# A change to a kernel

A Trainium2 kernel in raw Bass. Each change is traced through the code before it is run; then its result is given, and at the end why.

## The inputs

From the reference program:

~~~python
kernel_name = 'mk_decoder_preln_d2_seqx_r8_6fa470'
~~~

The reference program's inputs, by name, type and shape:

~~~text
x: float32 [16, 64, 128]
ctx_768: float32 [16, 64, 96]
mask_BxS2_bk0: bool [16, 64]
L0_attn_qkv_kernel: float32 [128, 384]
L0_attn_qkv_bias: float32 [1, 384]
L0_xattn_Wq: float32 [128, 128]
L0_xattn_bq: float32 [128]
L0_xattn_Wk: float32 [96, 128]
L0_xattn_bk: float32 [128]
L0_xattn_Wv: float32 [96, 128]
L0_xattn_bv: float32 [128]
L0_ffn_gate_w: float32 [8, 128]
L0_ffn_w1: float32 [8, 128, 128]
L0_ffn_b1: float32 [8, 128]
L0_ffn_w2: float32 [8, 128, 128]
L0_ffn_b2: float32 [8, 128]
L0_ffn_w3: float32 [8, 128, 128]
L0_ffn_b3: float32 [8, 128]
L0_ffn_sw1: float32 [128, 128]
L0_ffn_sb1: float32 [128]
L0_ffn_sw2: float32 [128, 128]
L0_ffn_sb2: float32 [128]
L0_ffn_sw3: float32 [128, 128]
L0_ffn_sb3: float32 [128]
L1_attn_A: float32 [32, 32]
L1_attn_B: float32 [32, 128]
L1_attn_C: float32 [128, 32]
L1_attn_gamma: float32 [128]
L1_attn_beta: float32 [128]
L1_xattn_W_q: float32 [128, 512]
L1_xattn_W_k: float32 [96, 512]
L1_xattn_W_v: float32 [96, 512]
L1_xattn_W_o: float32 [512, 128]
L1_xattn_b_o: float32 [128]
L1_ffn_Wg: float32 [128, 8]
L1_ffn_W1: float32 [8, 128, 256]
L1_ffn_W2: float32 [8, 256, 128]
~~~

## The kernel

This version passes the check below. Parts that the changes do not touch are left out, as marked.

~~~python
import concourse.bass as bass
from concourse import mybir
from contextlib import ExitStack
def decoder_kernel(nc: bass.Bass, w, out):
    fp32 = mybir.dt.float32
    bf16 = mybir.dt.bfloat16
    int32 = mybir.dt.int32
    uint8 = mybir.dt.uint8
    ALU = mybir.AluOpType
    ACT = mybir.ActivationFunctionType
    AX = mybir.AxisListType
    B, S, D = w["x"].shape
    DC = w["ctx_768"].shape[2]
    P = 128
    NT = B * S // P
    N = B * S
    HALF = N // 2
    EPS = 1e-5
    CH, HD = 16, 8
    GT = S // CH
    NPAIR = S // (2 * GT)
    VW = 2 * HD + 1
    VN = 2 * VW
    ATTN_SCALE = 1.0 / (2.0 * D) ** 0.5
# ... lines 25 to 27 left out
    NHP = H1 // 2
# ... lines 29 to 31 left out
    CAP = N // E1
    NS = 32
    BQ = P // NS
    ROUNDS = 6
    CLAMP = 1.0e6
    BITS, STEP = 30, 2
    NC = 2 ** STEP - 1
    HT = NT // 2
    HB = B // 2
    ctx = ExitStack()
    with ctx:
        def sb(name, shape, dt=fp32):
            return ctx.enter_context(nc.sbuf_tensor(name, shape, dt))
        def sem(name):
            return ctx.enter_context(nc.semaphore(name))
        def per_row(ap, n):
            return ap.unsqueeze(2).broadcast_to([ap.shape[0], ap.shape[1], n])
        def per_col(ap, n):
            return ap.unsqueeze(1).broadcast_to([ap.shape[0], n, ap.shape[1]])
        bank = [ctx.enter_context(nc.psum_tensor(f"bank{i}", [P, 512], fp32)) for i in range(8)]
        X = sb("X", [P, NT, D])
        XN = sb("XN", [P, NT, D])
        XT = sb("XT", [P, N])
# ... lines 55 to 57 left out
        CTX = sb("CTX", [P, NT, DC])
        CTXT = sb("CTXT", [DC, N])
        ident = sb("ident", [P, P])
        perm = sb("perm", [P, P], bf16)
        causal = sb("causal", [P, NPAIR, S], bf16)
# ... lines 63 to 80 left out
        BT = sb("BT", [P, NS])
        CT = sb("CT", [P, BQ, D])
# ... lines 83 to 95 left out
        KH = Wb[:, 0:N].rearrange("p (c n t) -> p n c t", c=CH, t=GT)
        VH = Wb[:, N:2 * N].rearrange("p (c n t) -> p n c t", c=CH, t=GT)
        QA = Wb[:, 2 * N:4 * N].rearrange("p (n g a) -> p n g a", g=2, a=S)
# ... lines 99 to 101 left out
        CTXTM = maskf[0:DC, :]
        QKVT = sb("QKVT", [P, 3, N])
        big = sb("big", [P, 16 * N])
        VD = big[:, 0:2 * N].rearrange("p (n r a) -> p n r a", r=2, a=S)
        KB = big[:, 8 * N:].rearrange("p (a n k) -> p a n k", a=NPAIR, k=S)
# ... lines 107 to 110 left out
        QH = V2[:, :, :].rearrange("p c s -> p (c s)").rearrange("p (c n t) -> p n c t", c=CH, t=GT)
        VB = B * NPAIR * VW
        VP = VB
# ... lines 114 to 117 left out
        OT = sb("OT", [P, N])
# ... lines 119 to 122 left out
        PTs = sb("PTs", [P, 2, 512])
# ... lines 124 to 149 left out
        ST = sb("ST", [P, 2, 2, S])
        GA = QKVT[:, 2, :].rearrange("p (t d) -> p t d", d=D)
        GB = XN[:, :, :]
        nanm = QKVT[:, 1, :].bitcast(int32).rearrange("p (t d) -> p t d", d=D)
        qkv_d = [nc.dram_tensor(f"{name}_scratch", [P, N], fp32).ap() for name in ("q", "k", "v")]
        o_d = nc.dram_tensor("o_scratch", [2, P, HALF], fp32).ap()
        def pair_of(name):
            return [sem(f"{name}_a"), sem(f"{name}_b")]
# ... lines 158 to 176 left out
        c_misc = sem("c_misc")
        v_step = sem("v_step")
# ... lines 179 to 207 left out
        vb_act = sem("vb_act")
# ... lines 209 to 213 left out
        a_trc = sem("a_trc")
        a_pv = sem("a_pv")
        a_norm = sem("a_norm")
# ... lines 217 to 264 left out
        r_psum = sem("r_psum")
        r_sub = sem("r_sub")
        r_exp = sem("r_exp")
        r_hit = sem("r_hit")
        r_cnt = sem("r_cnt")
        r_eq = sem("r_eq")
        r_pre = sem("r_pre")
        m_up = sem("m_up")
        m_gelu = sem("m_gelu")
        m_down = sem("m_down")
        m_ys = sem("m_ys")
        m_done = sem("m_done")
        st_out = sem("st_out")
        block = ctx.enter_context(nc.Block())
        def half(h):
            return slice(h * HALF, (h + 1) * HALF)
        def tiles(h):
            return slice(h * HT, (h + 1) * HT)
        def kv_bank(j):
            return 2 + j % 4 if j < 8 else j % 4
        SEARCH = BITS // STEP
        @block.sync
        def _(sp):
            def tokens(ap):
                return ap.rearrange("b s d -> (b s) d").rearrange("(t p) d -> p t d", p=P)
            for h in range(2):
                sp.dma_start(X[:, tiles(h), :], tokens(w["x"])[:, tiles(h), :]).then_inc(ld_x[h], 16)
            sp.dma_start(Wqkv[:, :], w["L0_attn_qkv_kernel"]).then_inc(ld_qkv, 16)
            sp.dma_start(vecs[0:3, :].rearrange("s (c e) -> s c e", e=HD),
                         w["L0_attn_qkv_bias"].rearrange("o (c s e) -> (o s) c e", s=3, e=HD)).then_inc(ld_vecs, 16)
            for row, name in ((3, "L0_xattn_bq"), (4, "L0_xattn_bk"), (13, "L0_ffn_sb1"), (22, "L0_ffn_sb3")):
                sp.dma_start(vecs[row:row + 1, :], w[name].unsqueeze(0)).then_inc(ld_vecs, 16)
            for row, name in ((5, "L0_ffn_b1"), (14, "L0_ffn_b3"), (23, "L0_ffn_gate_w")):
                sp.dma_start(vecs[row:row + 8, :], w[name]).then_inc(ld_vecs, 16)
            sp.dma_start(CTX[:, :, :], tokens(w["ctx_768"])).then_inc(ld_ctx, 16)
            sp.dma_start(Wk0[:, :], w["L0_xattn_Wk"]).then_inc(ld_x0, 16)
            sp.dma_start(Wv0[:, :], w["L0_xattn_Wv"]).then_inc(ld_x0, 16)
            sp.dma_start(Wq0[:, :], w["L0_xattn_Wq"]).then_inc(ld_x0, 16)
            def by_head(s):
                return qkv_d[s].rearrange("(c e) (h x) -> e h c x", e=HD, x=S).rearrange("e h c x -> (e h) c x")
            for s, copied, stored in ((1, k_copied, st_k), (0, q_copied, st_q), (2, v_copied, st_v)):
                sp.wait_ge(copied, 2)
                sp.dma_start(qkv_d[s], QKVT[:, s, :]).then_inc(stored, 16)
            for s, stored, dst, loaded in ((1, st_k, Wb[:, 0:N], ld_kh),
                                           (0, st_q, V2[:, :, :].rearrange("p c s -> p (c s)"), ld_qh),
                                           (2, st_v, Wb[:, N:2 * N], ld_vh)):
                sp.wait_ge(stored, 16)
                sp.dma_start(dst.rearrange("p (c x) -> p c x", x=S), by_head(s)).then_inc(loaded, 16)
            for h in range(2):
                sp.wait_ge(o_act[h], 1)
# ... lines 315 to 332 left out
        def _(pool):
# ... lines 334 to 336 left out
            nc.gpsimd.affine_select(out=ident[:, :], in_=ident[:, :], compare_op=ALU.not_equal, fill=1.0, base=0,
                                    pattern=[[-1, P]], channel_multiplier=1).then_inc(c_ident, 1)
            nc.gpsimd.memset(Apow[:, 0, 0, :], 0.0).then_inc(c_azero, 1)
            nc.gpsimd.memset(att[:, 0:VP], 0.0).then_inc(c_fill, 1)
            nc.gpsimd.memset(CT[:, :, :], 0.0).then_inc(c_fill, 1)
            nc.gpsimd.memset(causal[:, :, :], 0.0).then_inc(c_fill, 1)
            pool.wait_ge(xn_ready[1], HT)
            pool.dma_start(bv0[:, :], w["L0_xattn_bv"].partition_broadcast(P)).then_inc(ld_bv, 16)
            pool.dma_start(masku[:, :], w["mask_BxS2_bk0"].rearrange("b s -> (b s)").partition_broadcast(P)
                           ).then_inc(ld_mask, 16)
            nc.gpsimd.memset(trib[:, :], 1.0).then_inc(c_fill, 1)
            nc.gpsimd.iota(jconst[:, :, :], pattern=[[1, NC], [0, E1]], base=1, channel_multiplier=0).then_inc(c_misc, 1)
            nc.gpsimd.memset(onesb[:, :], 1.0).then_inc(c_misc, 1)
            pool.wait_ge(c_ident, 1)
            nc.gpsimd.tensor_copy(perm[:, :].rearrange("k (g c t) -> k g c t", g=2, c=CH),
                                  ident[:, :].rearrange("k (g t c) -> k g c t", g=2, c=CH)).then_inc(c_misc, 1)
            for e in range(E0):
                nc.gpsimd.memset(em8[:, :, e], float(e - E0)).then_inc(c_misc, 1)
            nc.gpsimd.memset(comb[:, :, E0], 1.0).then_inc(c_misc, 1)
            pool.wait_ge(c_fill, 4)
            for g2 in range(2):
                pool.wait_ge(c_misc, 4 + E0 + g2)
                part = causal[g2 * S:(g2 + 1) * S, :, :]
                nc.gpsimd.affine_select(out=part, in_=part, compare_op=ALU.is_ge, fill=-1.0e38, base=0,
                                        pattern=[[0, NPAIR], [-1, S]], channel_multiplier=1).then_inc(c_misc, 1)
            pool.wait_ge(c_misc, 4 + E0 + 2)
            nc.gpsimd.affine_select(out=trib[:, :], in_=trib[:, :], compare_op=ALU.is_gt, fill=0.0, base=0,
                                    pattern=[[1, P]], channel_multiplier=-1).then_inc(c_misc, 1)
            for p2 in range(2):
                pool.wait_ge(c_misc, 4 + E0 + 3 + p2)
                nc.gpsimd.memset(Vb[p2 * S:(p2 + 1) * S, :, :, p2, 2 * HD], 1.0).then_inc(c_misc, 1)
            pool.wait_ge(c_misc, 4 + E0 + 2 + 1 + 2)
            pool.wait_ge(c_heads, 1)
            pool.wait_ge(ld_kh, 16)
            nc.gpsimd.tensor_scalar(KB[:, NPAIR - 1, :, :].rearrange("p n (c t) -> p n c t", t=GT), KH,
                                    pairs[:, NPAIR - 1:NPAIR], None, ALU.mult).then_inc(kb_pool, 1)
            pool.wait_ge(kb_pool, 1)
            pool.wait_ge(ld_vh, 16)
            nc.gpsimd.tensor_copy(VD[:, :, 0, :].rearrange("p n (c t) -> p n c t", t=GT), VH).then_inc(vd_pool, 1)
            pool.wait_ge(vd_pool, 1)
            for dst, name, one in ((W1a, "L0_ffn_w1", "L0_ffn_sw1"), (W3a, "L0_ffn_w3", "L0_ffn_sw3"),
                                   (W2a, "L0_ffn_w2", "L0_ffn_sw2")):
                pool.dma_start(dst[:, 0:E0, :], w[name].rearrange("e d f -> d e f")).then_inc(ld_f0, 16)
                pool.dma_start(dst[:, E0, :], w[one]).then_inc(ld_f0, 16)
            pool.dma_start(b2a[0:E0, :], w["L0_ffn_b2"]).then_inc(ld_f0, 16)
            pool.dma_start(b2a[E0:E0 + 1, :], w["L0_ffn_sb2"].unsqueeze(0)).then_inc(ld_f0, 16)
# ... lines 383 to 385 left out
            pool.dma_start(Wo1[:, :, :], w["L1_xattn_W_o"].rearrange("(h p) d -> p h d", p=P)).then_inc(ld_x1, 16)
            for dst, name in ((gamma, "L1_attn_gamma"), (beta, "L1_attn_beta"), (bo, "L1_xattn_b_o")):
                pool.dma_start(dst[:, :], w[name].partition_broadcast(P)).then_inc(ld_rows, 16)
            pool.dma_start(Wg[:, :], w["L1_ffn_Wg"]).then_inc(ld_rows, 16)
            for h in range(2):
# ... lines 391 to 409 left out
        C_MISC = 4 + E0 + 2 + 1 + 2
        @block.tensor
        def _(pe):
            mm = nc.tensor.matmul
            def transpose_xn(n, h, b):
                pe.wait_ge(xn_ready[h], HT * (n + 1))
                if n == 2 and h == 1:
                    pe.wait_ge(g_combc[0], 1)
                if n == 3 and h == 0:
                    pe.wait_ge(g_combc[1], 1)
                for t in range(HT):
                    last = nc.tensor.transpose(bank[b][:, t * P:(t + 1) * P], XN[:, h * HT + t, :], ident[:, :])
                last.then_inc(xt_psum[h], 1)
            pe.wait_ge(c_ident, 1)
            pe.wait_ge(ld_vecs, 128)
            nc.tensor.transpose(bank[4][:, 0:31], vecs[:, :], ident[0:31, 0:31]).then_inc(prep_psum, 1)
            pe.wait_ge(c_wp, 1)
            pe.wait_ge(prep_act, 1)
            for h in range(2):
                transpose_xn(0, h, h)
                pe.wait_ge(xt_ready[h], 1)
                for i, s in enumerate((1, 0, 2)):
                    mm(bank[2 + 3 * h + i][:, :], Wp[:, s, :], XT[:, half(h)], start=True, stop=True
                       ).then_inc(p_psum[h], 1)
            pe.wait_ge(ld_ctx, 16)
            for h in range(2):
                pe.wait_ge(xt_ready[h], 1)
                for t in range(HT):
                    last = nc.tensor.transpose(bank[h][0:DC, t * P:(t + 1) * P], CTX[:, HT * h + t, :], ident[:, :])
                last.then_inc(prep_psum, 1)
            pe.wait_ge(ld_ssm, 144)
            pe.wait_ge(k_copied, 1)
            nc.tensor.transpose(bank[2][:, 0:NS], Bn[:, :], ident[0:NS, 0:NS])
            nc.tensor.transpose(bank[2][:, NS:NS + P], Cn[:, :, :].rearrange("p q n -> p (q n)"), ident[:, :])
            nc.tensor.transpose(bank[2][:, NS + P:NS + 2 * P], Apow[:, 0, 0, :], ident[:, :]).then_inc(prep_psum, 1)
            pe.wait_ge(ld_x0, 48)
            pe.wait_ge(prep_act, 3)
            for h in range(2):
                mm(bank[h][:, :], Wk0[:, :], CTXT[:, half(h)], start=True, stop=True).then_inc(prep_psum, 1)
            pe.wait_ge(q_copied, 2)
            pe.wait_ge(v_copied, 2)
            for h in range(2):
                for t in range(HT):
                    last = mm(bank[6 + h][:, t * P:(t + 1) * P], CTXT[:, (HT * h + t) * P:(HT * h + t + 1) * P],
                              Wv0[:, :], start=True, stop=True)
                last.then_inc(v0_psum, 1)
            def transpose_values(g):
                if g == 0:
                    pe.wait_ge(vd_pool, 1)
                    pe.wait_ge(vd_act, 1)
                if g == 2:
                    pe.wait_ge(v0_ready, 2)
                for i in range(4):
                    last = nc.tensor.transpose(bank[4 + g][:, i * P:(i + 1) * P],
                                               VD[:, 4 * g + i, :, :].rearrange("p r a -> p (r a)"), ident[:, :])
                last.then_inc(v2_psum, 1)
            def scores(n):
                if n == 0:
                    pe.wait_ge(c_misc, C_MISC)
                    pe.wait_ge(prep_act, 5)
                    pe.wait_ge(pow_ready, 1)
                if n >= 3:
                    pe.wait_ge(a_sub, n - 2)
                dst = bank[n % 3]
                mm(dst[:, :], perm[:, :], causal[:, :, :].rearrange("p a (t c) -> p a c t", c=CH), start=True,
                   stop=False)
                if n == 0:
                    pe.wait_ge(kb_dve, 4)
                    pe.wait_ge(kb_act, 3)
                    pe.wait_ge(kb_pool, 1)
                    pe.wait_ge(qa_dve, 2)
                mm(dst[:, :], QA[:, n, :, :].rearrange("p g a -> p (g a)"), KB[:, :, n, :], start=False, stop=True).then_inc(a_scores, 1)
            def transpose_probs(n):
                pe.wait_ge(a_exp, n + 1)
                if n == 1:
                    pe.wait_ge(vb_act, 2)
                if n >= 2:
                    pe.wait_ge(a_trc, n - 1)
                for p4 in range(4):
                    last = nc.tensor.transpose(bank[3 + n % 2][:, p4 * P:(p4 + 1) * P],
                                               Es[:, n % 3, p4 * P:(p4 + 1) * P], ident[:, :])
                last.then_inc(a_tr, 1)
            def weigh_values(n):
                pe.wait_ge(a_trc, n + 1)
                if n == 0:
                    pe.wait_ge(vb_act, 4)
                    pe.wait_ge(vb_dve, 4)
                if n >= 1:
                    pe.wait_ge(a_norm, n)
                for p4 in range(4):
                    first = (4 * n + p4) * 2 * VW
                    last = mm(bank[5][:, p4 * VN:(p4 + 1) * VN],
                              PTs[:, n % 2, p4 * P:(p4 + 1) * P], att[:, first:first + VN], start=True, stop=True)
                last.then_inc(a_pv, 1)
            def outputs_by_feature(h):
                pe.wait_ge(a_norm, HB * (h + 1))
                if h == 0:
                    pe.wait_ge(pow_ready, ROUNDS)
                for pair in range(NPAIR):
                    last = nc.tensor.transpose(bank[(6, 0)[h] + pair // 4][0:S, (pair % 4) * P:(pair % 4 + 1) * P],
                                               Opos[:, h, pair, :, :].rearrange("p e b -> p (e b)"), ident[:, :])
                    if pair % 4 == 3:
                        last.then_inc(o_psum[h], 1)
            def power(r):
                pe.wait_ge(pow_ready, r)
                if r == 1:
                    pe.wait_ge(vb_dve, 4)
                mm(bank[7][:, 0:P], Apow[:, r - 1, 1, :], Apow[:, r - 1, 0, :], start=True, stop=True)
                mm(bank[7][:, P:2 * P], Apow[:, r - 1, 0, :], Apow[:, r - 1, 1, :], start=True, stop=True
                   ).then_inc(pow_psum, 1)
            def outputs_by_token(h):
                pe.wait_ge(ld_o[h], 16)
                if h == 0:
                    pe.wait_ge(o_act[0], 1)
                else:
                    pe.wait_ge(b_added[0], 1)
                for t in range(HT):
                    last = nc.tensor.transpose(bank[6][:, t * P:(t + 1) * P],
                                               OT[:, (h * HT + t) * P:(h * HT + t + 1) * P], ident[:, :])
                last.then_inc(x_psum[h], 1)
            def cross0_q(h):
                pe.wait_ge(xt_ready[h], 2)
                mm(bank[6][:, :], Wq0[:, :], XT[:, half(h)], start=True, stop=True).then_inc(b_q[h], 1)
            def cross0_scores(h):
                pe.wait_ge(b_qc[h], 1)
                pe.wait_ge(prep_act, 5)
                for i in range(HB):
                    u, o, r, b = i // 4, (i // 2) % 2, i % 2, h * HB + i
                    last = mm(bank[6][o * S:(o + 1) * S, (2 * u + r) * S:(2 * u + r + 1) * S],
                              Q0T[:, b * S:(b + 1) * S], K0T[:, b * S:(b + 1) * S], start=True, stop=True)
                last.then_inc(b_scores[h], 1)
            def cross0_transpose(h):
                pe.wait_ge(b_prob[h], 1)
                for u in range(2):
                    last = nc.tensor.transpose(bank[6][:, u * P:(u + 1) * P],
                                               E0s[:, h * HALF + u * P:h * HALF + (u + 1) * P], ident[:, :])
                last.then_inc(b_tr[h], 1)
            def cross0_values(h):
                pe.wait_ge(b_trc[h], 1)
                pe.wait_ge(v0_ready, 2)
                for i in range(HB):
                    u, o, r, t = i // 4, (i // 2) % 2, i % 2, i // 2
                    first = h * HALF + 2 * P + u * P + o * S
                    last = mm(bank[6][r * S:(r + 1) * S, t * P:(t + 1) * P], E0s[r * S:(r + 1) * S, first:first + S],
                              V0[r * S:(r + 1) * S, h * HT + t, :], start=True, stop=True)
                last.then_inc(b_pv[h], 1)
            def gate(h):
                pe.wait_ge(xt_ready[h], 3)
                for t in range(HT):
                    tt = h * HT + t
                    last = mm(bank[7][:, t * E0:(t + 1) * E0], XT[:, tt * P:(tt + 1) * P], cols[:, 23:31],
                              start=True, stop=True)
                last.then_inc(g_psum[h], 1)
            def gate_transpose(h):
                pe.wait_ge(g_comb[h], 1)
                for t in range(HT):
                    last = nc.tensor.transpose(bank[7][0:E0 + 1, t * P:(t + 1) * P], comb[:, h * HT + t, :],
                                               ident[:, :])
                last.then_inc(g_combt[h], 1)
            def up0_first(h, e):
                i = (E0 + 1) * h + e
                if i == 0:
                    pe.wait_ge(ld_f0, 128)
                    pe.wait_ge(o_act[1], 1)
                    pe.wait_ge(o_dve[1], 1)
                    pe.wait_ge(kv_ready, 8)
                if e == 0:
                    pe.wait_ge(xt_ready[h], 3)
                if i >= 2:
                    pe.wait_ge(f_silu, i - 1)
                mm(bank[i % 2][:, :], W1a[:, e, :], XT[:, half(h)], start=True, stop=True).then_inc(f_h1, 1)
            def up0_third(h, e):
                i = (E0 + 1) * h + e
                if i >= 2:
                    pe.wait_ge(f_h, i - 1)
                mm(bank[2 + i % 2][:, :], W3a[:, e, :], XT[:, half(h)], start=True, stop=True).then_inc(f_h3, 1)
            def up0(h, e):
                up0_first(h, e)
                up0_third(h, e)
# ... lines 589 to 618 left out
            def inject(h):
                pe.wait_ge(xt_ready[h], 4)
                for q in range(BQ):
                    first = h * HALF + q * 2 * S
                    last = mm(bank[7][q * NS:(q + 1) * NS, 0:2 * S], BT[:, :], XT[:, first:first + 2 * S],
                              start=True, stop=False, skip_group_check=True)
                last.then_inc(s_psum[h], 1)
            def widen(h, r):
                k = 2 ** r
                pe.wait_ge(s_state[h], r + 1)
                dst = bank[7][:, 0:2 * S].rearrange("p (b s) -> p b s", s=S)[:, :, k:S]
                mm(dst, Apow[:, r, 1, :], ST[:, h, :, 0:S - k], start=False, stop=(r == ROUNDS - 1),
                   skip_group_check=True).then_inc(s_psum[h], 1)
            def read_out(h):
                pe.wait_ge(s_state[h], ROUNDS + 1)
                if h == 1:
                    pe.wait_ge(s_gelu[0], 1)
                mm(bank[6][:, :], ST[:, h, :, :].rearrange("p b s -> p (b s)"),
                   CT[:, :, :].rearrange("p q d -> p (q d)"), start=True, stop=True).then_inc(s_y[h], 1)
            def queries1(h, i):
                if i == 0:
                    pe.wait_ge(xt_ready[h], 5)
                    pe.wait_ge(f_part, 2 * (E0 + 1))
                if i >= 2:
                    pe.wait_ge(c_qc[h], i - 1)
                mm(bank[4 + 2 * h + i % 2][:, :], Wq1[:, i * P:(i + 1) * P], XT[:, half(h)], start=True, stop=True
                   ).then_inc(c_q[h], 1)
# ... lines 646 to 662 left out
            def transpose_probs1(t):
                pe.wait_ge(c_prob, t + 1)
                if t >= 1:
                    pe.wait_ge(c_trc, t)
                for hp in range(NHP):
                    last = nc.tensor.transpose(bank[2][:, hp * P:(hp + 1) * P],
                                               Es[:, t % 3, hp * P:(hp + 1) * P], ident[:, :])
                last.then_inc(c_tr, 1)
# ... lines 671 to 683 left out
            def project_out(t):
                pe.wait_ge(c_otc, 2 * t + 2)
                if t >= 1:
                    pe.wait_ge(c_added, t)
                for hp in range(NHP):
                    last = mm(bank[5][:, 0:D], OTs[:, t % 2, hp, :], Wo1[:, hp, :],
                              start=(hp == 0), stop=(hp == NHP - 1))
                last.then_inc(c_wo, 1)
            def up1(e, f, h):
                i = 4 * e + 2 * h + f
                if e == 0 and f == 0:
                    pe.wait_ge(xt_ready[h], 6)
                if i == 0:
                    pe.wait_ge(c_otc, 2 * NT)
                    pe.wait_ge(ld_f1, 16 * (1 + E1))
                if i >= 4:
                    pe.wait_ge(m_gelu, i - 3)
                mm(bank[i % 4][:, :], W1b[:, e, f * P:(f + 1) * P], XT[:, half(h)], start=True, stop=True
                   ).then_inc(m_up, 1)
            def down1(e, h):
                pe.wait_ge(m_gelu, 4 * e + 2 * h + 2)
                if e == 0:
                    pe.wait_ge(c_added, NT)
                else:
                    pe.wait_ge(m_ys, 2 * (e - 1) + h + 1)
                for t in range(HT):
                    tile = slice((HT * h + t) * P, (HT * h + t + 1) * P)
                    for f in range(F1):
                        last = mm(bank[4 + h][:, t * P:(t + 1) * P], hid[:, e % 2, f, tile], W2b[:, e, f, :],
                                  start=(f == 0), stop=(f == F1 - 1))
                last.then_inc(m_down, 1)
            def route(h):
                pe.wait_ge(xt_ready[h], 6)
                for t in range(HT):
                    tt = HT * h + t
                    last = mm(bank[7][:, tt * E1:(tt + 1) * E1], XT[:, tt * P:(tt + 1) * P], Wg[:, :],
                              start=True, stop=True)
                last.then_inc(r_psum, 1)
            def count(i):
                pe.wait_ge(r_hit, i + 1)
                mm(bank[6][:, 0:NC * E1 * NT], onesb[:, :], hit[:, :, :].rearrange("p a t -> p (a t)"),
                   start=True, stop=True).then_inc(r_cnt, 1)
            def count_next(rounds):
                i = next(rounds, None)
                if i is not None:
                    count(i)
                if i == SEARCH:
                    prefix()
            def prefix():
                pe.wait_ge(r_eq, 1)
                mm(bank[7][:, 0:NT * E1], trib[:, :], eqb[:, :, :].rearrange("p t e -> p (t e)"),
                   start=True, stop=False, skip_group_check=True)
                for t in range(NT - 1):
                    last = mm(bank[7][:, (t + 1) * E1:NT * E1], onesb[:, :], per_col(eqb[:, t, :], NT - 1 - t),
                              start=False, stop=(t == NT - 2), skip_group_check=True)
                last.then_inc(r_pre, 1)
# ... lines 740 to 866 left out
        def _(act):
            AF = nc.scalar.activation
            def copy_xt(n, h, b):
                act.wait_ge(xt_psum[h], n + 1)
                AF(XT[:, half(h)], bank[b][:, :], ACT.Copy).then_inc(xt_ready[h], 1)
            act.wait_ge(c_azero, 1)
            for q in range(BQ):
# ... lines 874 to 878 left out
            AF(Wp[:, :, :].rearrange("d s (c e) -> d c s e", e=HD),
               Wqkv[:, :].rearrange("d (c s e) -> d c s e", s=3, e=HD), ACT.Copy).then_inc(c_wp, 1)
            act.wait_ge(prep_psum, 1)
            AF(cols[:, :], bank[4][:, 0:31], ACT.Copy).then_inc(prep_act, 1)
            copy_xt(0, 0, 0)
            act.wait_ge(prep_act, 1)
            def by_head(bank_i):
                return bank[bank_i][:, :].rearrange("p (n h t) -> p n h t", h=CH, t=GT)
            def head_rows(s, h):
                return QKVT[:, s, :].rearrange("p (h n t) -> p n h t", h=CH, t=GT)[:, h * HB:(h + 1) * HB, :, :]
            act.wait_ge(p_psum[0], 1)
            AF(head_rows(1, 0), by_head(2), ACT.Identity, bias=cols[:, 1:2]).then_inc(k_copied, 1)
# ... lines 891 to 897 left out
            for h in range(2):
                act.wait_ge(prep_psum, 2 + h)
                AF(CTXT[:, half(h)], bank[h][0:DC, :], ACT.Copy).then_inc(prep_act, 1)
            act.wait_ge(prep_psum, 4)
            act.wait_ge(c_fill, 4)
            AF(BT[:, :], bank[2][:, 0:NS], ACT.Copy)
            for q in range(BQ):
                rows = slice(q * NS, (q + 1) * NS)
                AF(CT[rows, q, :], bank[2][rows, NS:NS + P], ACT.Copy)
            AF(Apow[:, 0, 1, :], bank[2][:, NS + P:NS + 2 * P], ACT.Copy).then_inc(pow_ready, 1)
            for h in range(2):
                act.wait_ge(prep_psum, 5 + h)
# ... lines 910 to 912 left out
            for a in range(4, 7):
                AF(KB[:, a, :, :].rearrange("p n (c t) -> p n c t", t=GT), KH, ACT.Copy, scale=pairs[:, a:a + 1]
                   ).then_inc(kb_act, 1)
            act.wait_ge(ld_vh, 16)
            AF(VD[:, :, 1, :].rearrange("p n (c t) -> p n c t", t=GT), VH, ACT.Copy).then_inc(vd_act, 1)
            def value_blocks(g):
                act.wait_ge(v2_psum, g + 1)
                act.wait_ge(c_misc, C_MISC)
                for r in range(2):
                    rows = slice(r * S, (r + 1) * S)
                    for g2 in range(2):
                        last = AF(Vb[rows, 4 * g:4 * g + 4, :, r, g2 * HD:(g2 + 1) * HD],
                                  bank[4 + g][rows, :].rearrange("p (n e q r g) -> p n q r g e", n=4, e=HD, r=2, g=2
                                                                 )[:, :, :, r, g2, :], ACT.Copy)
                    last.then_inc(vb_act, 1)
            def power(r):
                act.wait_ge(pow_psum, r)
                AF(Apow[:, r, :, :], bank[7][:, 0:2 * P].rearrange("p (a n) -> p a n", a=2), ACT.Copy
                   ).then_inc(pow_ready, 1)
            def exponentials(n):
                act.wait_ge(a_sub, n + 1)
                AF(Es[:, n % 3, :], Es[:, n % 3, :], ACT.Exp, scale=ATTN_SCALE).then_inc(a_exp, 1)
            def copy_probs(n):
                act.wait_ge(a_tr, n + 1)
                if n >= 2:
                    act.wait_ge(a_pv, n - 1)
                AF(PTs[:, n % 2, :], bank[3 + n % 2][:, :], ACT.Copy).then_inc(a_trc, 1)
            def outputs_by_feature(h):
                act.wait_ge(o_psum[h], 1)
                if h == 1:
                    act.wait_ge(st_o[0], 16)
                AF(OT2[:, :, 0:S // 2].rearrange("p c (q g t) -> p q g c t", q=4, g=2)[:, :, 0, :, :],
                   bank[(6, 0)[h]][0:S, :].rearrange("p (q g c t) -> p q g c t", q=4, g=2, c=CH)[:, :, 0, :, :], ACT.Copy)
                AF(OT2[:, :, 0:S // 2].rearrange("p c (q g t) -> p q g c t", q=4, g=2)[:, :, 1, :, :],
                   bank[(6, 0)[h]][0:S, :].rearrange("p (q g c t) -> p q g c t", q=4, g=2, c=CH)[:, :, 1, :, :], ACT.Copy
                   ).then_inc(o_act[h], 1)
            def cross0_q(h):
                act.wait_ge(b_q[h], 1)
                AF(Q0T[:, half(h)], bank[6][:, :], ACT.Identity, bias=cols[:, 3:4]).then_inc(b_qc[h], 1)
            def cross0_exp(h):
                act.wait_ge(b_sub[h], 1)
                e = E0s[:, h * HALF:h * HALF + 2 * P]
                AF(e, e, ACT.Exp, scale=XATTN0_SCALE).then_inc(b_exp[h], 1)
            def cross0_copy(h):
                act.wait_ge(b_tr[h], 1)
                AF(E0s[:, h * HALF + 2 * P:(h + 1) * HALF], bank[6][:, 0:2 * P], ACT.Copy).then_inc(b_trc[h], 1)
            def gate_exp(h):
                act.wait_ge(g_sub[h], 1)
                AF(rt[:, 1, tiles(h), :], rt[:, 1, tiles(h), :], ACT.Exp).then_inc(g_exp[h], 1)
            def gate_copy(h):
                act.wait_ge(g_combt[h], 1)
                AF(combT[:, half(h)], bank[7][0:E0 + 1, :], ACT.Copy).then_inc(g_combc[h], 1)
            def silu(h, e):
                i = (E0 + 1) * h + e
                act.wait_ge(f_h1, i + 1)
                if i >= 1:
                    act.wait_ge(f_h, i)
                AF(sil0[:, :], bank[i % 2][:, :], ACT.Silu, bias=cols[:, 5 + e:6 + e]).then_inc(f_silu, 1)
            def weigh0(h, e):
                i = (E0 + 1) * h + e
                act.wait_ge(f_out, i + 1)
                act.wait_ge(g_comb[h], 1)
                if i >= 2:
                    act.wait_ge(f_acc, i - 1)
                for t in range(HT):
                    tt = HT * h + t
                    last = AF(part0[:, i % 2, t, :], bank[4 + i % 2][:, t * P:(t + 1) * P], ACT.Copy,
                              scale=comb[:, tt, e:e + 1])
                last.then_inc(f_part, 1)
            def keys_values1(j):
                h, i = j // 8, (j % 8) // 2
                act.wait_ge(kv_psum, j + 1)
                dst = K1T[:, i, half(h)] if j % 2 == 0 else V1[:, HT * h + i, :]
                AF(dst, bank[kv_bank(j)][:, :], ACT.Copy).then_inc(kv_ready, 1)
            def gelu_states(h):
                act.wait_ge(s_y[h], 1)
                AF(GA[:, tiles(h), :], bank[6][:, :].rearrange("p (t d) -> p t d", d=D), ACT.Gelu
                   ).then_inc(s_gelu[h], 1)
            def queries1(h, i):
                act.wait_ge(c_q[h], i + 1)
                AF(Q1T[:, i, half(h)], bank[4 + 2 * h + i % 2][:, :], ACT.Copy).then_inc(c_qc[h], 1)
            def exponentials1(t):
                act.wait_ge(c_sub, t + 1)
                AF(Es[:, t % 3, :], Es[:, t % 3, :], ACT.Exp, scale=XATTN1_SCALE).then_inc(c_exp, 1)
            def copy_probs1(t):
                act.wait_ge(c_tr, t + 1)
                if t >= 2:
                    act.wait_ge(c_pv, t - 1)
                AF(PTs[:, t % 2, :], bank[2][:, :], ACT.Copy).then_inc(c_trc, 1)
            def copy_values1(t):
                act.wait_ge(c_pv, t + 1)
                if t >= 2:
                    act.wait_ge(c_wo, t - 1)
                for b2 in range(2):
                    AF(OTs[:, t % 2, :, b2 * S:(b2 + 1) * S],
                       bank[3 + b2][:, 0:NHP * S].rearrange("p (h n) -> p h n", n=S), ACT.Copy).then_inc(c_otc, 1)
            def gelu(e, f, h):
                i = 4 * e + 2 * h + f
                act.wait_ge(m_up, i + 1)
                if e >= 2:
                    act.wait_ge(m_down, 2 * (e - 2) + h + 1)
                AF(hid[:, e % 2, f, half(h)], bank[i % 4][:, :], ACT.Gelu).then_inc(m_gelu, 1)
            def copy_ys(e, h):
                act.wait_ge(m_down, 2 * e + h + 1)
                AF(ys[:, e, tiles(h), :], bank[4 + h][:, :].rearrange("p (t d) -> p t d", d=D), ACT.Copy
                   ).then_inc(m_ys, 1)
# ... lines 1019 to 1110 left out
        def _(dve):
            V = nc.vector
            steps = [0]
            def then(ins):
                steps[0] += 1
                ins.then_inc(v_step, 1)
                dve.wait_ge(v_step, steps[0])
            def moments(src, h):
                for t in range(h * HT, (h + 1) * HT):
                    last = V.bn_stats(stats[:, t, :], src[:, t, :])
                then(last)
                for t in range(h * HT, (h + 1) * HT):
                    last = V.bn_aggr(mv[:, t, :], stats[:, t, :])
                then(last)
            def root_guess(h):
                r, var, bits = rs[:, 0, tiles(h)], rs[:, 1, tiles(h)], rs[:, 4, tiles(h)]
                then(V.tensor_scalar(var, mv[:, tiles(h), 1], EPS, None, ALU.add))
                then(V.tensor_scalar(bits.bitcast(int32), var.bitcast(int32), 1, None, ALU.logical_shift_right))
                then(V.tensor_tensor(r.bitcast(int32), magic[:, :], bits.bitcast(int32), ALU.subtract))
            def root_third(h):
                r, var, y2, p = (rs[:, i, tiles(h)] for i in range(4))
                then(V.tensor_tensor(y2, r, r, ALU.mult))
                then(V.tensor_tensor(y2, y2, var, ALU.mult))
                then(V.tensor_scalar(p, y2, 0.375, -1.25, ALU.mult, ALU.add))
                then(V.tensor_tensor(p, p, y2, ALU.mult))
                then(V.scalar_tensor_tensor(r, p, 1.875, r, ALU.add, ALU.mult))
            def root_second(h):
                r, var, y2, p = (rs[:, i, tiles(h)] for i in range(4))
                then(V.tensor_tensor(y2, r, r, ALU.mult))
                then(V.scalar_tensor_tensor(p, y2, -0.5, var, ALU.mult, ALU.mult))
                then(V.scalar_tensor_tensor(r, p, 1.5, r, ALU.add, ALU.mult))
            def root(h):
                root_guess(h)
                root_third(h)
                root_second(h)
            def ln_moments(n, h):
                if n == 3:
                    dve.wait_ge(f_acc, (E0 + 1) * (h + 1))
                moments(X, h)
            def ln_apply(n, h):
                if n >= 1:
                    dve.wait_ge(xt_ready[h], n)
                for t in range(h * HT, (h + 1) * HT):
                    V.tensor_scalar(XN[:, t, :], X[:, t, :], mv[:, t, 0:1], rs[:, 0, t:t + 1], ALU.subtract, ALU.mult
                                    ).then_inc(xn_ready[h], 1)
            def layernorm(n, h):
                ln_moments(n, h)
                root(h)
                ln_apply(n, h)
            def less_max(logits, cut, sub_done):
                then(V.tensor_reduce(rv[:, 0, cut], logits, AX.X, ALU.max))
                V.tensor_tensor(rt[:, 1, cut, :], logits, per_row(rv[:, 0, cut], E0), ALU.subtract).then_inc(sub_done, 1)
            def over_sum(cut, exp_done):
                dve.wait_ge(exp_done, 1)
                then(V.tensor_reduce(rv[:, 1, cut], rt[:, 1, cut, :], AX.X, ALU.add))
                then(V.reciprocal(rv[:, 2, cut], rv[:, 1, cut]))
                then(V.tensor_tensor(rt[:, 0, cut, :], rt[:, 1, cut, :], per_row(rv[:, 2, cut], E0), ALU.mult))
            def first_max(src, one_hot, cut):
                then(V.tensor_reduce(rv[:, 3, cut], src, AX.X, ALU.max))
                then(V.tensor_tensor(rt[:, 2, cut, :], src, per_row(rv[:, 3, cut], E0), ALU.is_equal))
                then(V.tensor_tensor(rt[:, 2, cut, :], rt[:, 2, cut, :], em8[:, cut, :], ALU.mult))
                then(V.tensor_reduce(rv[:, 4, cut], rt[:, 2, cut, :], AX.X, ALU.min))
                then(V.tensor_tensor(one_hot, em8[:, cut, :], per_row(rv[:, 4, cut], E0), ALU.is_equal))
# ... lines 1174 to 1181 left out
            for h in range(2):
                dve.wait_ge(prep_act, 1)
                dve.wait_ge(p_psum[h], 2)
                V.tensor_scalar(QKVT[:, 0, :].rearrange("p (h n t) -> p n h t", h=CH, t=GT)[:, h * HB:(h + 1) * HB, :, :],
                                bank[3 + 3 * h][:, :].rearrange("p (n h t) -> p n h t", h=CH, t=GT),
                                cols[:, 0:1], None, ALU.add).then_inc(q_copied, 1)
            def mask_context():
                dve.wait_ge(ld_mask, 16)
                V.tensor_copy(maskf[:, :], masku[:, :]).then_inc(mask_ready, 1)
                dve.wait_ge(mask_ready, 1)
                V.tensor_scalar(maskrow[:, :], maskf[0:1, :], 1.0, 2.0 ** 127, ALU.subtract, ALU.mult
                                ).then_inc(mask_ready, 1)
                dve.wait_ge(mask_ready, 2)
                dve.wait_ge(prep_act, 3)
                V.tensor_tensor(CTXTM, CTXT[:, :], CTXTM, ALU.mult).then_inc(mask_ready, 1)
# ... lines 1197 to 1204 left out
            for a in range(4):
                V.tensor_scalar(KB[:, a, :, :].rearrange("p n (c t) -> p n c t", t=GT), KH, pairs[:, a:a + 1], None,
                                ALU.mult).then_inc(kb_dve, 1)
            dve.wait_ge(ld_qh, 16)
            for g2 in range(2):
                V.tensor_scalar(QA[:, :, g2, :].rearrange("p n (c t) -> p n c t", t=GT), QH, evens[:, g2:g2 + 1], None,
                                ALU.mult).then_inc(qa_dve, 1)
            def value_blocks(g):
                dve.wait_ge(v2_psum, g + 1)
                dve.wait_ge(c_misc, C_MISC)
                for r in range(2):
                    rows = slice(r * S, (r + 1) * S)
                    for g2 in range(2):
                        last = V.tensor_copy(Vb[rows, 4 * g:4 * g + 4, :, r, g2 * HD:(g2 + 1) * HD],
                                             bank[4 + g][rows, :].rearrange("p (n e q r g) -> p n q r g e", n=4, e=HD, r=2,
                                                                            g=2)[:, :, :, r, g2, :])
                    last.then_inc(vb_dve, 1)
            def normalise(n):
                dve.wait_ge(a_pv, n + 1)
                o = bank[5][:, 0:4 * VN].rearrange("p (q v) -> p q v", q=4)[:, :, 0:2 * VW]
                o = o.rearrange("p q (r v) -> p q r v", r=2)
                then(V.reciprocal(rO[:, n, :].rearrange("p (q r) -> p q r", r=2), o[:, :, :, 2 * HD]))
                inv = rO[:, n, :].rearrange("p (q r) -> p q r", r=2)
                for g2 in range(2):
                    rows = slice(g2 * S, (g2 + 1) * S)
                    last = V.tensor_tensor(
                        Opos[rows, n // HB, :, :, n % HB].rearrange("p (q r) e -> p q r e", r=2),
                        o[rows, :, :, g2 * HD:(g2 + 1) * HD],
                        inv[rows, :, :].unsqueeze(3).broadcast_to([S, 4, 2, HD]), ALU.mult)
                last.then_inc(a_norm, 1)
            def subtract_max(n):
                dve.wait_ge(a_scores, n + 1)
                s = bank[n % 3][:, :].rearrange("p (a s) -> p a s", s=S)
                then(V.tensor_reduce(mx0[:, n, :], s, AX.X, ALU.max))
                if n >= 3:
                    dve.wait_ge(a_tr, n - 2)
                V.tensor_tensor(Es[:, n % 3, :].rearrange("p (a s) -> p a s", s=S), s, per_row(mx0[:, n, :], S),
                                ALU.subtract).then_inc(a_sub, 1)
            def outputs_by_feature(h):
                dve.wait_ge(o_psum[h], 2)
                if h == 1:
                    dve.wait_ge(st_o[0], 16)
                for g2 in range(2):
                    last = V.tensor_copy(
                        OT2[:, :, S // 2:S].rearrange("p c (q g t) -> p q g c t", q=4, g=2)[:, :, g2, :, :],
                        bank[(7, 1)[h]][0:S, :].rearrange("p (q g c t) -> p q g c t", q=4, g=2, c=CH)[:, :, g2, :, :])
                last.then_inc(o_dve[h], 1)
            def add_attention(h):
                dve.wait_ge(x_psum[h], 1)
                then(V.tensor_tensor(X[:, tiles(h), :], bank[6][:, :].rearrange("p (t d) -> p t d", d=D),
                                     X[:, tiles(h), :], ALU.add))
            def cross0_sub(h):
                dve.wait_ge(b_scores[h], 1)
                s = bank[6][:, 0:2 * P].rearrange("p (a s) -> p a s", s=S)
                e = E0s[:, h * HALF:h * HALF + 2 * P].rearrange("p (a s) -> p a s", s=S)
                then(V.tensor_reduce(sm[:, NT + h, 0, 0:4], s, AX.X, ALU.max))
                V.tensor_tensor(e, s, per_row(sm[:, NT + h, 0, 0:4], S), ALU.subtract).then_inc(b_sub[h], 1)
            def cross0_prob(h):
                dve.wait_ge(b_exp[h], 1)
                e = E0s[:, h * HALF:h * HALF + 2 * P].rearrange("p (a s) -> p a s", s=S)
                then(V.tensor_reduce(sm[:, NT + h, 1, 0:4], e, AX.X, ALU.add))
                then(V.reciprocal(sm[:, NT + h, 2, 0:4], sm[:, NT + h, 1, 0:4]))
                V.tensor_tensor(e, e, per_row(sm[:, NT + h, 2, 0:4], S), ALU.mult).then_inc(b_prob[h], 1)
            def cross0_add(h):
                dve.wait_ge(b_pv[h], 1)
                V.tensor_tensor(X[:, tiles(h), :], bank[6][:, :].rearrange("p (t d) -> p t d", d=D),
                                X[:, tiles(h), :], ALU.add).then_inc(b_added[h], 1)
                dve.wait_ge(b_added[h], 1)
            def gate_sub(h):
                dve.wait_ge(g_psum[h], 1)
                less_max(bank[7][:, 0:HT * E0].rearrange("p (t e) -> p t e", e=E0), tiles(h), g_sub[h])
            def gate_first(h):
                cut = tiles(h)
                over_sum(cut, g_exp[h])
                first_max(rt[:, 0, cut, :], rt[:, 3, cut, :], cut)
            def gate_second(h):
                cut = tiles(h)
                then(V.scalar_tensor_tensor(rt[:, 4, cut, :], rt[:, 3, cut, :], -2.0, rt[:, 0, cut, :], ALU.mult, ALU.add))
                first_max(rt[:, 4, cut, :], rt[:, 5, cut, :], cut)
                then(V.tensor_tensor(rt[:, 3, cut, :], rt[:, 3, cut, :], rt[:, 5, cut, :], ALU.add))
                V.tensor_tensor(comb[:, cut, 0:E0], rt[:, 3, cut, :], rt[:, 0, cut, :], ALU.mult).then_inc(g_comb[h], 1)
                dve.wait_ge(g_comb[h], 1)
            def gate0(h, e):
                i = (E0 + 1) * h + e
                dve.wait_ge(f_silu, i + 1)
                dve.wait_ge(f_h3, i + 1)
                if i >= 2:
                    dve.wait_ge(f_out, i - 1)
                V.scalar_tensor_tensor(hid0[:, i % 2, :], bank[2 + i % 2][:, :], cols[:, 14 + e:15 + e],
                                       sil0[:, :], ALU.add, ALU.mult).then_inc(f_h, 1)
            def state(h, r):
                dve.wait_ge(s_psum[h], r + 1)
                V.tensor_copy(ST[:, h, :, :], bank[7][:, 0:2 * S].rearrange("p (b s) -> p b s", s=S)
                              ).then_inc(s_state[h], 1)
            def states_moments(h):
                dve.wait_ge(s_gelu[h], 1)
                moments(GA, h)
            def states_apply(h):
                for t in range(h * HT, (h + 1) * HT):
                    last = V.tensor_scalar(GB[:, t, :], GA[:, t, :], mv[:, t, 0:1], rs[:, 0, t:t + 1], ALU.subtract,
                                           ALU.mult)
                then(last)
            def norm_states(h):
                states_moments(h)
                root(h)
                states_apply(h)
            def affine_states(h):
                cut = tiles(h)
                dve.wait_ge(ld_rows, 64)
                then(V.tensor_tensor(GB[:, cut, :], GB[:, cut, :], per_col(gamma[:, :], HT), ALU.mult))
                then(V.tensor_tensor(GB[:, cut, :], GB[:, cut, :], per_col(beta[:, :], HT), ALU.add))
# ... lines 1316 to 1330 left out
            def subtract_max1(t):
                dve.wait_ge(c_scores, t + 1)
                s = bank[t % 2][:, :].rearrange("p (a s) -> p a s", s=S)
                then(V.tensor_reduce(sm[:, t, 0, :], s, AX.X, ALU.max))
                if t >= 3:
                    dve.wait_ge(c_tr, t - 2)
                V.tensor_tensor(Es[:, t % 3, :].rearrange("p (a s) -> p a s", s=S), s,
                                per_row(sm[:, t, 0, :], S), ALU.subtract).then_inc(c_sub, 1)
            def probs1(t):
                dve.wait_ge(c_exp, t + 1)
                e = Es[:, t % 3, :].rearrange("p (a s) -> p a s", s=S)
                then(V.tensor_reduce(sm[:, t, 1, :], e, AX.X, ALU.add))
                V.reciprocal(sm[:, t, 2, :], sm[:, t, 1, :]).then_inc(c_sum, 1)
            def add1(t):
                dve.wait_ge(bo_added, t // HT + 1)
                dve.wait_ge(c_wo, t + 1)
                V.tensor_tensor(X[:, t, :], bank[5][:, 0:D], X[:, t, :], ALU.add).then_inc(c_added, 1)
                if t % HT == HT - 1:
                    dve.wait_ge(c_added, t + 1)
            def search_bits():
                dve.wait_ge(c_misc, C_MISC)
                for i in range(SEARCH):
                    last = V.tensor_scalar(jshift[:, i, :], jconst[:, :, :].rearrange("p j e -> p (j e)"),
                                           BITS - STEP * (i + 1), None, ALU.logical_shift_left)
                then(last)
# ... lines 1356 to 1404 left out
            def add_expert(e):
                for t in range(NT):
                    if t % HT == 0:
                        dve.wait_ge(m_ys, 2 * e + t // HT + 1)
                    last = V.scalar_tensor_tensor(X[:, t, :], ys[:, e, t, :], rt[:, 9, t, e:e + 1], X[:, t, :],
                                                  ALU.mult, ALU.add)
                    if e == E1 - 1:
                        last.then_inc(m_done, 1)
                if e < E1 - 1:
                    then(last)
# ... lines 1415 to 1550 left out
_NAMES = ["x", "ctx_768", "mask_BxS2_bk0", "L0_attn_qkv_kernel", "L0_attn_qkv_bias", "L0_xattn_Wq", "L0_xattn_bq",
# ... lines 1552 to 1556 left out
def kernel(**inputs):
# ... lines 1558 to 1563 left out
    for name in _NAMES:
        a = np.ascontiguousarray(inputs[name])
        arrays[f"in_{name}"] = a
        w[name] = nc.dram_tensor(f"in_{name}", a.shape, _mybir.dt.from_np(a.dtype), kind="ExternalInput").ap()
    out = nc.dram_tensor("out", arrays["in_x"].shape, _mybir.dt.float32, kind="ExternalOutput").ap()
# ... lines 1569 to 1572 left out
~~~

## The check

Each version is built for the chip and then run in the instruction-level simulator with its race detector on. The run must end, and the outputs must be finite and agree with the reference within bounds. A version can fail by a data race, a semaphore race, a deadlock, NaN or inf, wrong values, a read of memory that it has not written, or a refusal by the build. The simulator fills memory that was never written with NaN and refuses most reads of bytes that still belong to an earlier tile.

## Change 1, to the kernel above

~~~diff
--- before.py
+++ after.py
@@ -280,6 +280,8 @@
             return slice(h * HALF, (h + 1) * HALF)
         def tiles(h):
             return slice(h * HT, (h + 1) * HT)
+        def pv(n):
+            return bank[5][:, n % 3 * 4 * VN:(n % 3 + 1) * 4 * VN]
         def kv_bank(j):
             return 2 + j % 4 if j < 8 else j % 4
         SEARCH = BITS // STEP
@@ -356,9 +358,9 @@
             pool.wait_ge(c_fill, 4)
             for g2 in range(2):
                 pool.wait_ge(c_misc, 4 + E0 + g2)
-                part = causal[g2 * S:(g2 + 1) * S, :, :]
+                part = causal[g2 * S:(g2 + 1) * S, :, :].rearrange("p a (c t) -> p a c t", t=GT)
                 nc.gpsimd.affine_select(out=part, in_=part, compare_op=ALU.is_ge, fill=-1.0e38, base=0,
-                                        pattern=[[0, NPAIR], [-1, S]], channel_multiplier=1).then_inc(c_misc, 1)
+                                        pattern=[[0, NPAIR], [-1, CH], [-CH, GT]], channel_multiplier=1).then_inc(c_misc, 1)
             pool.wait_ge(c_misc, 4 + E0 + 2)
             nc.gpsimd.affine_select(out=trib[:, :], in_=trib[:, :], compare_op=ALU.is_gt, fill=0.0, base=0,
                                     pattern=[[1, P]], channel_multiplier=-1).then_inc(c_misc, 1)
@@ -471,8 +473,7 @@
                 if n >= 3:
                     pe.wait_ge(a_sub, n - 2)
                 dst = bank[n % 3]
-                mm(dst[:, :], perm[:, :], causal[:, :, :].rearrange("p a (t c) -> p a c t", c=CH), start=True,
-                   stop=False)
+                mm(dst[:, :], perm[:, :], causal[:, :, :].rearrange("p a k -> p (a k)"), start=True, stop=False)
                 if n == 0:
                     pe.wait_ge(kb_dve, 4)
                     pe.wait_ge(kb_act, 3)
@@ -494,11 +495,11 @@
                 if n == 0:
                     pe.wait_ge(vb_act, 4)
                     pe.wait_ge(vb_dve, 4)
-                if n >= 1:
-                    pe.wait_ge(a_norm, n)
+                if n >= 3:
+                    pe.wait_ge(a_norm, n - 2)
                 for p4 in range(4):
                     first = (4 * n + p4) * 2 * VW
-                    last = mm(bank[5][:, p4 * VN:(p4 + 1) * VN],
+                    last = mm(pv(n)[:, p4 * VN:(p4 + 1) * VN],
                               PTs[:, n % 2, p4 * P:(p4 + 1) * P], att[:, first:first + VN], start=True, stop=True)
                 last.then_inc(a_pv, 1)
             def outputs_by_feature(h):
@@ -1221,7 +1222,7 @@
                     last.then_inc(vb_dve, 1)
             def normalise(n):
                 dve.wait_ge(a_pv, n + 1)
-                o = bank[5][:, 0:4 * VN].rearrange("p (q v) -> p q v", q=4)[:, :, 0:2 * VW]
+                o = pv(n).rearrange("p (q v) -> p q v", q=4)[:, :, 0:2 * VW]
                 o = o.rearrange("p q (r v) -> p q r v", r=2)
                 then(V.reciprocal(rO[:, n, :].rearrange("p (q r) -> p q r", r=2), o[:, :, :, 2 * HD]))
                 inv = rO[:, n, :].rearrange("p (q r) -> p q r", r=2)
~~~

### Trace

1. The diff, hunk by hunk.
   - `pv(n)`: new helper giving columns `n % 3 * 4 * VN` onward, 4*VN wide, of `bank[5]`.
   - gpsimd `causal` fill: `part` becomes a (c t) view with pattern `[[0, NPAIR], [-1, CH], [-CH, GT]]`; `c_misc` is still incremented once per half.
   - `scores`: the mask matmul reads `causal` flat instead of through `(t c) -> a c t`.
   - `weigh_values`: `if n >= 1: a_norm >= n` becomes `if n >= 3: a_norm >= n - 2`; output goes to `pv(n)`.
   - `normalise`: reads `pv(n)` instead of columns 0 to 4*VN.

2. Sizes. A full-bank copy `XT[:, half(h)], bank[b][:, :]` makes HALF = 512, so N = 1024. Row slices `g2 * S:(g2 + 1) * S` over 128 partitions make S = 64, so B = 16, GT = 4, NPAIR = 8, HB = 8. VW = 17 and VN = 34, so a slot is 136 columns. The slots are 0..135, 136..271 and 272..407. All lie under 512, and `pv` is defined before the engine blocks. No access leaves the bank; all three slots share bank 5.

3. Does the causal mask keep its meaning?
   - Before, storage column s held the test p - s >= 0, and the matmul emitted column c*4 + t from storage t*16 + c.
   - Now storage column c*4 + t holds p - c - 16*t.
   - For c = 0, t = 0 both test key 0. For c = 5, t = 2 both test key 37. For c = 15, t = 3 both test key 63.
   - The channel index starts at each 64-row part as before.
   - The flat read `p a k -> p (a k)` is 8*64 = 512 columns, one bank of output, in the same (a, c, t) order that `KB` is filled in through `(c t)`.

   The mask values agree.

4. Is the mask written before its read? `memset(causal)` increments `c_fill`, and Pool waits `c_fill >= 4`. The two selects wait on `c_misc` 4+E0+g2, then increment it. `scores(0)` waits `c_misc >= C_MISC`, which counts every increment listed. The select operand has a partition dim and three free dims, in SBUF, with no PSUM involved. The closing line is `pe.wait_ge(c_misc, C_MISC)`.

5. Is a slot overwritten before its reader finishes?
   - n = 0, 1, 2 use slots 0, 1, 2 with no `a_norm` wait.
   - n = 3 reuses slot 0 and waits `a_norm >= 1`, which `normalise(0)` gives.
   - n = 8 reuses slot 2 and waits 6, so `normalise(5)` is done.
   - n = 15 reuses slot 0 and waits 13, so `normalise(12)` is done.

   The last `tensor_tensor` of `normalise` carries the increment, and the reciprocal is waited on through `then`; the first of the two multiplies precedes the second on the same queue. Byte overlap is closed.

6. Does `start=True` in one slot spoil another? Each of the four matmuls per n is complete in itself, `start=True, stop=True`, with no later accumulation. The Trainium skill's PSUM page says a first matmul clears written bits over its bank and quadrants, not data. Finished values in neighbouring slots remain.

7. Is a bank-level order still there between TensorE writing slot n+1 and VectorE reading slot n? Before, `weigh_values(1)` waited `a_norm >= 1`, so `normalise(0)` had finished with bank 5 before any new write there. Now:
   - `weigh_values(1)` waits only `a_trc >= 2`.
   - `normalise(0)` starts at `a_pv >= 1`, given by the last matmul of `weigh_values(0)`. It reads columns 0..135 of all 128 partitions.
   - `weigh_values(1)` writes columns 136..271 of all 128 partitions.

   Both touch bank 5 in all four quadrants.

8. Can another chain restore that order? `a_trc` 2 comes from `copy_probs(1)`, which waits `a_tr` 2, then `a_exp` 2, then `a_sub` 2, so `subtract_max(1)`. If VectorE ran `normalise(0)` ahead of `subtract_max(1)`, the chain would pass through it. The VectorE call order is left out. `Es` has three slots and `scores` runs three banks ahead, a layout for `subtract_max` running ahead of `normalise`; the dropped waits only gain anything in that order. On a middle trip, `weigh_values(8)` waits `a_norm >= 6`, so `normalise(6)` and `normalise(7)` may both still be reading bank 5 while it writes.

9. Do disjoint columns help? The Trainium skill's PSUM page says they do not: a TensorE write and a VectorE read in the same bank and quadrant collide even at disjoint columns, and the guard must go by bank and quadrant. The printed code elsewhere keeps that rule: `project_out` uses only D of 512 columns yet waits `c_added`, and `outputs_by_feature` gives ScalarE and VectorE different banks. The removed `a_norm >= n` was the one printed line giving this order for bank 5. This suspicion stays open and leads to a conflict.

10. Remaining places.
    - `PTs` reuse: `copy_probs(n)` waits `a_pv >= n - 1`, unaffected.
    - Semaphores: `a_norm` is still incremented once per n; later waits `HB * (h + 1)` are 8 and 16, reachable.
    - Deadlock: every new wait is weaker than the old one, so no cycle is added.
    - The view in `normalise`, 136 columns as q=4 by 34, then r=2 by 17, matches the writer's `p4 * VN`.

11. Weighing. The mask rewrite is value-preserving, and the slot ring is sound by bytes. The ring lives in a single PSUM bank, and the waits dropped were the printed order between TensorE's writes and VectorE's reads there. The expected first failure is a bank conflict on bank 5, from `weigh_values(1)` against `normalise(0)`. The doubt is the unseen VectorE order and whether the detector works at bank level or at byte level.

Verdict before the run: it fails with a data race (chance of passing: 31 in 100).

### Result

The version failed with a data race.

~~~text
PsumBankConflict: PSUM bank conflict (core 0): DVE READ(bank5) and the earlier PE WRITE(bank5) both use PSUM bank 5, partitions 0-31, and nothing orders them: the earlier instruction is PE instruction #82 and engine DVE is only synchronized with PE instructions through #72.
Prior Instruction I-384 :  PE Matmult out=[dt.float32@bank5_set+238:[[512, 128], [1, 34]]] in=[dt.float32@att_set+238:[[4224, 128], [1, 34]], dt.float32@PTs_set+896:[[1024, 128], [1, 128]]] start_tensor_calc=True stop_tensor_calc=True tile_size=(128, 128) tile_position=(0, 0)  update:S[a_pv]++1
Current Instruction I-2434 : DVE Reciprocal wait:S[a_pv]>=1 out=[dt.float32@rO_set:[[128, 128], [1, 8]]] in=[dt.float32@bank5_set+16:[[512, 128], [17, 8]]]  update:S[v_step]++1
~~~

## Trying a fix

Steps 7 and 9 found it: I-384 writes `bank5_set+238`, slot 1 and `p4` 3 (136 + 102), the last matmul of `weigh_values(1)`; I-2434, waiting `a_pv` >= 1, is the reciprocal of `normalise(0)`. DVE's sync reaches PE #72, not #82.

~~~diff
--- before.py
+++ after.py
@@ -282,5 +282,5 @@
             return slice(h * HT, (h + 1) * HT)
         def pv(n):
-            return bank[5][:, n % 3 * 4 * VN:(n % 3 + 1) * 4 * VN]
+            return bank[6 if n < HB and n % 2 == 1 else 5][:, 0:4 * VN]
         def kv_bank(j):
             return 2 + j % 4 if j < 8 else j % 4
@@ -496,6 +496,6 @@
                     pe.wait_ge(vb_act, 4)
                     pe.wait_ge(vb_dve, 4)
-                if n >= 3:
-                    pe.wait_ge(a_norm, n - 2)
+                if n >= 2:
+                    pe.wait_ge(a_norm, n if n > HB else n - 1)
                 for p4 in range(4):
                     first = (4 * n + p4) * 2 * VW
~~~

Trips 0 to 7 alternate banks 5 and 6, each waiting for that bank's previous `normalise`; trip 8 waits 7, and later trips wait `a_norm >= n`. Bank 6 is free then: `weigh_values(0)` waits for all value blocks, and `outputs_by_feature(0)` waits `a_norm >= 8`. No wait exceeds the original, so no deadlock is added. The remaining risk is a left-out use of bank 6, or a mask fault hidden so far. Chance of passing: 87 in 100.

The patched version passed the check.

The run confirms that this bank split and these waits satisfy the check; the patched version was not run on a chip, and neither hunk was tested alone. The fault is cured. "each waiting for that bank's previous `normalise`" is false for trips 0 and 1, which have no `a_norm` wait. The three-slot ring is given up: two banks serve trips 0 to 7, and from trip 9 the original wait is back. The mask rewrite stays.

## Why change 1 failed

The deciding rule, from the message and the Trainium skill's PSUM page, is ordering by bank and quadrant. In the first kernel `if n >= 1: pe.wait_ge(a_norm, n)` protected the pair. That page measures a TensorE write against a VectorE read at disjoint columns as a collision on every execute, so an overlap on a chip would be harmed (not run).

The trace in hindsight. Steps 7 to 9 decided it. One support in step 9 states true facts but does not support its point: "The printed code elsewhere keeps that rule: `project_out` uses only D of 512 columns yet waits `c_added`". `project_out` writes and `add1` reads the same `bank[5][:, 0:D]`, so that wait covers overlapping bytes and shows nothing about bank-level ordering. Step 8 guessed at left-out VectorE calls. The result settles both doubts of step 11: the checker objects at bank level although the columns are disjoint, and the unseen VectorE order did not order this pair. The slot, mask and semaphore counts hold, and the patched version keeps the mask rewrite.

To carry over. When a change splits one PSUM bank into slots and relaxes a wait between two engines that access it, check order by bank and quadrant, not by columns; a ring needs its slots in separate banks, or in separate quadrants of one bank, to earn the looser wait. Here every slot spans all four quadrants, so separate banks were needed.
